# A change to a kernel

A Trainium2 kernel in raw Bass. Each change is traced through the code before it is run; then its result is given, and at the end why.

## The inputs

From the reference program:

~~~python
kernel_name = 'mk_decoder_postln_d2_seqx_r8_729a65'
~~~

The reference program's inputs, by name, type and shape:

~~~text
x: float32 [4, 256, 256]
itok_BxS_13_99985: int32 [4, 256]
ctx_2048: float32 [4, 256, 256]
itok_BxS_0_1023: int32 [4, 256]
L0_attn_Wq: float32 [256, 256]
L0_attn_Wk: float32 [256, 256]
L0_attn_Wv: float32 [256, 256]
L0_attn_Wo: float32 [256, 256]
L0_ffn_U: float32 [8, 256, 64]
L0_ffn_V: float32 [8, 64, 256]
L0_ffn_W1: float32 [256, 256]
L0_ffn_b1: float32 [256]
L0_ffn_W2: float32 [256, 8]
L0_ffn_b2: float32 [8]
L1_attn_proj_in_w: float32 [256, 256]
L1_attn_proj_in_b: float32 [256]
L1_attn_proj_out_w: float32 [256, 256]
L1_attn_proj_out_b: float32 [256]
L1_attn_A: float32 [256, 16]
L1_attn_B_w: float32 [16, 256]
L1_attn_C_w: float32 [256, 16]
L1_attn_D_param: float32 [256]
L1_xattn_W_kvc: float32 [256, 64]
L1_xattn_W_dq: float32 [256, 96]
L1_xattn_W_uq: float32 [96, 2048]
L1_xattn_W_qr: float32 [96, 1024]
L1_xattn_W_uk: float32 [64, 2048]
L1_xattn_W_kr: float32 [64, 64]
L1_xattn_W_uv: float32 [64, 2048]
L1_xattn_W_o: float32 [2048, 256]
L1_ffn_gate_w: float32 [16, 256]
L1_ffn_w_gate: float32 [16, 176, 256]
L1_ffn_w_up: float32 [16, 176, 256]
L1_ffn_w_down: float32 [16, 256, 176]
~~~

## The kernel

This version passes the check below. Parts that the changes do not touch are left out, as marked.

~~~python
def build(nc, d, out):
    import numpy as np
    from concourse import mybir
    from contextlib import ExitStack
    f32, f32r, bf16 = mybir.dt.float32, mybir.dt.float32r, mybir.dt.bfloat16
    i32, u16 = mybir.dt.int32, mybir.dt.uint16
    ALU = mybir.AluOpType
    ACT = mybir.ActivationFunctionType
    AX = mybir.AxisListType.X
    B, S, D = 4, 256, 256
    P = 128
    T = B * S
    NT = T // P
    DC = D // P
    HALF = 512
    NH = 16
    NPAIR = NH // 2
    PAD = 32
    HD0 = 16
    EPS = 1e-5
    QC, KVC = 96, 64
    MLA_SCALE = float((128 + 64) ** -0.5)
    ST = 16
# ... lines 24 to 28 left out
    NEG = -float(np.frombuffer(np.uint32(np.float32(1e30).view(np.uint32) & 0xFFFF0000).tobytes(), np.float32)[0])
    LATQ = 5
# ... lines 31 to 39 left out
    with ctx:
# ... lines 41 to 43 left out
        def sem(name):
            if name not in sems:
                sems[name] = ctx.enter_context(nc.semaphore(name))
            return sems[name]
        x_tok = sb("x_tok", [P, NT, D])
        xT = sb("xT", [P, DC, T])
        A = sb("A", [P, 16384])
        parts = sb("parts", [P, 10752], f32r)
        C = sb("C", [P, 8192])
        ctxT = sb("ctxT", [P, B, DC, 256])
        probs = sb("probs", [P, 5, 2, 256])
        probsT = sb("probsT", [P, 2, 2, 2, 256])
        ident = sb("ident", [P, P])
# ... lines 57 to 69 left out
        small = sb("small", [P, 12, 128])
# ... lines 71 to 78 left out
        rope = sb("rope", [P, 2, 2, HD0])
        seg_i = sb("seg_i", [P, NT], i32)
        seg_f = sb("seg_f", [P, NT])
        top8 = sb("top8", [P, NT, 8])
        psum = ctx.enter_context(nc.psum_tensor("psum", [P, 8, 512], f32))
        bank = [psum[:, i, :] for i in range(8)]
        def view(t, at, shape, dt=None):
            n = 1
            for k in shape[1:]:
                n *= k
            v = t[0:shape[0], at:at + n]
            if len(shape) == 3:
                v = v.rearrange("p (a b) -> p a b", a=shape[1])
            if len(shape) == 4:
                v = v.rearrange("p (a b c) -> p a b c", a=shape[1], b=shape[2])
            return v
        ctx_flat = ctxT[:, :, :, :].rearrange("p b c t -> p (b c t)")
        mask_m = ctx_flat[:, 0:1024].bitcast(bf16).rearrange("p (i k) -> p i k", i=NT)
        tab_qc = ctx_flat[:, 1024:1280]
        tab_qs = ctx_flat[:, 1280:1536]
        reset = ctx_flat[:, 1536:1664]
        distance = ctx_flat[:, 1664:1920]
# ... lines 101 to 130 left out
        free_P = probs[:, :, :, :].rearrange("p a b c -> p (a b c)")
        pinT = view(free_T, 0, [P, DC, D])
        poutT = view(free_T, 512, [P, DC, D])
        Cw2 = view(free_T, 1024, [P, DC, P])
        hid0 = view(A, 0, [P, 8, T])
        silu0 = probs[:, 0:4].rearrange("p r a b -> p r (a b)")
        h1T = view(A, 0, [P, DC, T])
        bc_s = view(A, 2048, [P, 2, HALF])
        vxa = view(A, 4096, [P, 4, T])
        xpT = view(A, 0, [P, DC, T])
# ... lines 141 to 147 stand in the diff
        om = view(A, 0, [P, NPAIR, T])
        keys_a = view(C, 0, [P, T])
        keys_b = view(C, 1024, [P, T])
        kv_tok = view(C, 2048, [P, NT, KVC])
        wqr_raw = view(C, 3584, [QC, NPAIR, P])
        wqr_swp = view(C, 4608, [QC, NPAIR, P])
        w_dq = view(C, 5632, [P, DC, QC])
        w_kvc = view(C, 5824, [P, DC, P])
# ... lines 156 to 158 left out
        iota4 = view(C, 6848, [P, 256])
        ropes = view(C, 7104, [P, 2, 512])
        wqr_raw_parts = view(parts, 0, [QC, 2, NPAIR, P])
        wqr_swp_parts = view(parts, 2048, [QC, 2, NPAIR, P])
        qk_parts = view(parts, 4096, [QC, 2, NPAIR, P])
        qc_parts = view(parts, 6144, [QC, 2, T])
# ... lines 165 to 171 left out
        QC_AT, X_AT = len(SPLIT0), len(SPLIT0) + 2
# ... lines 173 to 195 left out
        def loaded(eng, *names):
            for g in sorted({GROUP[n] for n in names}):
                eng.wait_ge(sem(g), 16 * len(LOADS[g]))
        def scan_unit(n):
            return n // 4 % 4, n // 16, n % 4
        SCAN_UNITS = 2 * ST
        def scale_tokens(eng, n, tiles, scale_op, done):
# ... lines 203 to 208 left out
            for i in tiles:
                at = ST * (4 * half + i) + 4 * q + j
# ... lines 211 to 218 left out
        def copy_probs(eng, n, v, causal_keys, copy, which):
            g, kcs = v // 2, 1 + v % 2 if causal_keys else 2
            G = g // AT_ONCE[n]
# ... lines 222 to 224 left out
            src = bank[2 + v % 2][:, 0:kcs * 256].rearrange("p (k j q) -> p k j q", k=kcs, j=2)
            copy(pT_slot(n, g)[:, 0:kcs, :, (v % 2) * P:(v % 2 + 1) * P], src
                 ).then_inc(sem(n + "pT" + which), 1)
        def group_at(n, step):
            G, r = divmod(step, 2 * AT_ONCE[n])
            return G if r == 0 and 0 <= G < B * NPAIR // AT_ONCE[n] else None
        def oct_at(o):
            return o // 2, 2 * (o % 2)
        def keys_of(b, kt):
            return slice(b * S + kt * P, b * S + (kt + 1) * P)
        def row_maxima(o, qt, groups):
# ... lines 236 to 245 stand in the diff
            return bank[(4 if i < 4 else 6) + i % 2][:, 0:D]
        block = ctx.enter_context(nc.Block())
        @block.sync
        def _(sp):
            def load(name, dst, src=None):
                sp.dma_start(dst, d[name] if src is None else src).then_inc(sem(GROUP[name]), 16)
            def load_x(k, cols):
                sp.dma_start(xT[:, :, cols], d["xT"][:, :, cols]).then_inc(sem(f"ld_xT{k}"), 16)
# ... lines 254 to 295 left out
            sp.wait_ge(sem("k_tok"), 1)
# ... lines 297 to 309 left out
        def _(pe):
            mm = pe.matmul
            def product3(o, left, right, first, last):
                for n, (l, r) in enumerate(((0, 0), (1, 0), (0, 1))):
                    ins = mm(o, left[l], right[r], start=first and n == 0, stop=last and n == 2,
                             skip_group_check=True)
                return ins
            def ln_transposes(k, half):
                for q in (2 * half, 2 * half + 1):
                    pe.wait_ge(sem("ln_x"), 8 * k + 2 * q + 2)
                    if q >= 2:
                        pe.wait_ge(sem("ln_xT"), 4 * k + q - 1)
# ... lines 322 to 328 stand in the diff
                for i in tiles:
                    if i >= 2:
                        pe.wait_ge(sem("ln_r"), 8 * k + i - 1)
                    emit(i, bank[6 + i % 2][:, 0:D]).then_inc(sem("fin"), 1)
            def close(k, emit):
                final(k, range(7), emit)
                ln_transposes(k, 0)
# ... lines 336 to 341 left out
            def attention(n, scores, apply, causal_keys, ring, filler=None):
                U = 2 * B * NPAIR
                for u in range(U + LAG[n] + 2 + 2 * AT_ONCE[n]):
# ... lines 345 to 361 left out
                    G = group_at(n, u - LAG[n] - 1 - 2 * AT_ONCE[n])
# ... lines 363 to 368 left out
            def turn(i):
# ... lines 370 to 372 left out
                for w in range(2):
                    for c in range(4):
                        at = NH * PAD * w + c * P
# ... lines 376 to 378 left out
            def heads_of_tile(i):
                if i % 2 == 0:
                    pe.wait_ge(sem("operand_lo"), (2, 5, 6, 7)[i // 2])
                if i >= 2:
                    pe.wait_ge(sem("rope_read"), i - 1)
                for dc in range(DC):
                    if i == 0 and dc == 1:
                        pe.wait_ge(sem("operand_lo"), 3)
# ... lines 387 to 390 left out
                    pe.wait_ge(sem("operand_lo"), 4)
# ... lines 392 to 429 left out
            def apply0(o):
                b, c0 = oct_at(o)
                pe.wait_ge(sem("a0_cut"), 2 * (o + 1))
                for cc in range(2):
                    for kt in range(2):
                        probs_of = expT0[o % 2] if kt == 0 else expT1[o % 2]
                        queries = (2 - kt) * P
                        for g in range(4):
                            at = (2 * g + cc) * queries
# ... lines 439 to 523 left out
                pe.wait_ge(sem("ln_xT"), 2 * (half + 1))
# ... lines 525 to 538 left out
                    pe.wait_ge(sem("ln_xT"), 4 + 2 * (half + 1))
# ... lines 540 to 548 left out
            def mixing(k):
# ... lines 550 to 553 left out
                for i in range(4):
                    for j in range(2):
                        at = 8 * (4 * half + i) + 2 * c + j
# ... lines 557 to 560 left out
            def fold(f):
# ... lines 562 to 564 left out
                for p in range(4 * f, 4 * f + 4) if f < 2 else range(2 * f - 4, 2 * f - 2):
                    for j in range(2):
                        h = 2 * p + j
                        if f < 2:
                            at = (p % 4) * P + (1 - j) * KVC
# ... lines 570 to 605 left out
            def in_proj(half):
                pe.wait_ge(sem("ln_xT"), 8 + 2 * (half + 1))
                for c in range(DC):
                    proj(bank[4 * half + c][:, :], pinT, c * P, half).then_inc(sem("s_xp"), 1)
            def step_sizes(half):
                pe.wait_ge(sem("s_xpT"), 2 * (half + 1))
                o = bank[(2, 7)[half]]
                for i in range(4):
                    at = (4 * half + i) * P
# ... lines 615 to 618 left out
            def tokens_back(half):
                for w in range(2):
                    o = bank[((3, 0), (4, 5))[half][w]]
                    for i in range(2):
                        at = (4 * half + 2 * w + i) * P
# ... lines 624 to 627 left out
            def transposes3(n):
                for name in ("s_scaled_a", "s_scaled_p"):
                    pe.wait_ge(sem(name), n + 1)
                for c in range(DC):
                    m = 2 * n + c
                    if m >= 4:
                        pe.wait_ge(sem("s_scan"), m - 3)
# ... lines 635 to 638 left out
            def state_sums(G):
                q, half = G % 4, G // 4
                pe.wait_ge(sem("s_scan"), 8 * (G + 1))
                for c in range(DC):
                    for j in range(4):
                        last = mm(bank[6 + half][32 * j:32 * j + 32, :], zsel[:, q, :], hs[:, G % 2, c, j, :],
                                  start=(q == 0 and c == 0), stop=(q == 3 and c == 1), skip_group_check=True)
                last.then_inc(sem("s_z"), 1)
            def outputs(half):
# ... lines 648 to 654 stand in the diff
                    last = mm(out3_bank(i), xpT[:, c, i * P:(i + 1) * P], poutT[:, c, :],
                              start=(c == 0), stop=(c == DC - 1))
                return last
            def key_latents(half):
                for c in range(DC):
                    last = mm(bank[4 + half][:, :], w_kvc[:, c, :],
# ... lines 661 to 672 stand in the diff
                    pe.wait_ge(sem("k_tokT"), 1)
                else:
                    pe.wait_ge(sem("k_latT"), 4)
                if half:
                    pe.wait_ge(sem("kr_out"), r + 1)
                mm(bank[5 - r][:, :], w_kr[:, r, :], keys_b[0:KVC, half * HALF:(half + 1) * HALF],
                   start=True, stop=True).then_inc(sem("k_rope"), 1)
# ... lines 680 to 688 stand in the diff
            tokens_back(0)
            ln_transposes(2, 1)
            in_proj(1)
            pe.wait_ge(sem("s_soft"), 1)
            pe.wait_ge(sem("x_p"), 2)
            for n in range(SCAN_UNITS):
# ... lines 695 to 717 left out
                    key_ropes(1, 1)
                if n == 18:
                    pe.wait_ge(sem("kr_out"), 4)
# ... lines 721 to 752 stand in the diff
                    pe.wait_ge(sem("q_add"), NPAIR * b + p + 1)
                    pe.wait_ge(sem("q_lat"), NPAIR * b + p + 1)
                o3 = o[:, :].rearrange("p (j k) -> p j k", j=2)
                for j in range(2):
                    last = mm(o3[:, j, :], qm[:, query_slot(NPAIR * b + p) + j, qt * P:(qt + 1) * P],
                              (keys_a, keys_b)[j][:, b * S:(b + 1) * S], start=True, stop=True,
                              skip_group_check=True)
                return last
            def apply4(g, o):
                b = g // 8
                for kc in range(2):
                    for j in range(2):
                        last = mm(o[KVC * j:KVC * j + KVC, 0:S], kv_tok[:, 2 * b + kc, :],
# ... lines 766 to 781 stand in the diff
            pe.wait_ge(sem("a4_oT"), B * NPAIR)
            def out4(i, o):
                for p in range(NPAIR):
                    last = mm(o, om[:, p, i * P:(i + 1) * P], vo_fold[:, p, :], start=(p == 0),
                              stop=(p == NPAIR - 1))
# ... lines 787 to 789 left out
            def gate_up(k):
                c, half = k // 2, k % 2
                hh = slice(half * HALF, (half + 1) * HALF)
# ... lines 793 to 796 left out
                for w, name in enumerate(("m_g", "m_u")):
                    if k == 1 and w == 1:
                        pe.wait_ge(sem("m_sub"), 1)
                    for dc in range(DC):
                        at = (DC * w + dc) * P
# ... lines 802 to 817 left out
            for half in range(2):
                if half:
                    ln_transposes(4, 1)
                pe.wait_ge(sem("ln_xT"), 16 + 2 * half + 2)
# ... lines 822 to 827 left out
                pe.wait_ge(sem("operand_lo"), X_AT + half + 1)
# ... lines 829 to 834 left out
            pe.wait_ge(sem("ln_r"), 32 + NT)
# ... lines 836 to 846 left out
        def _(dve):
            tt, ts, stt, cp = dve.tensor_tensor, dve.tensor_scalar, dve.scalar_tensor_tensor, dve.tensor_copy
            chain = [0]
            def link(ins):
                chain[0] += 1
                ins.then_inc(sem("dve_chain"), 1)
                dve.wait_ge(sem("dve_chain"), chain[0])
# ... lines 854 to 861 left out
                    ).then_inc(sem("ln_r"), 1)
                dve.wait_ge(sem("ln_r"), 8 * k + i + 1)
                link(dve.bn_stats(stats[:, i, :], x_tok[:, i, :]))
                dve.bn_aggr(meanvar[:, i, :], stats[:, i, :]).then_inc(sem("ln_v"), 1)
            def normalise(k, i):
                dve.wait_ge(sem("ln_v"), 8 * k + i + 1)
                dve.wait_ge(sem("ln_rstd"), 2 * k + i // 4 + 1)
                ts(x_tok[:, i, :], x_tok[:, i, :], meanvar[:, i, 0:1], rstd[:, i:i + 1],
                   ALU.subtract, ALU.mult).then_inc(sem("ln_x"), 1)
# ... lines 871 to 893 left out
            def split(n, row):
                src = small[:, row, :].rearrange("p (i w) -> p i w", w=16)
# ... lines 896 to 934 left out
                tt(both[:, 1], whole, both[:, 0].bitcast(f32), ALU.subtract).then_inc(sem("operand_lo"), 1)
# ... lines 936 to 1013 left out
            for k in range(16):
                half = k // 8
                dve.wait_ge(sem("r_silu"), k + 1)
                tt(hid0[:, k % 8, half * HALF:(half + 1) * HALF], silu0[:, k % 4, :], bank[k % 4][:, :],
                   ALU.mult).then_inc(sem("r_mul"), 1)
# ... lines 1019 to 1022 left out
            for k in range(8):
# ... lines 1024 to 1026 left out
                tt(vxa[:, c, half * HALF:(half + 1) * HALF], bc_s[:, k % 2, :], bank[(2 + k) % 4][:, :],
                   ALU.mult).then_inc(sem("f_vx"), 1)
            norm(2, 1.0, fin_bank)
            dve.wait_ge(sem("decayed"), 1)
            def step_done(half):
                cols = slice(64 * half, 64 * (half + 1))
                dve.wait_ge(sem("s_soft"), half + 1)
                tt(small[:, 3, cols], small[:, 2, cols], small[:, 1, cols], ALU.add).then_inc(sem("s_delta"), 1)
            def scan(m):
                n, c = m // 2, m % 2
                q, half, j = scan_unit(n)
                G = n // 4
                if G >= 2 and n % 4 == 0 and c == 0:
                    dve.wait_ge(sem("s_z"), G - 1)
                dve.wait_ge(sem("s_uT"), m + 1)
                for b in range(2):
                    at = slice(b * S, (b + 1) * S)
# ... lines 1044 to 1046 left out
                last.then_inc(sem("s_scan"), 1)
            def merge(half):
                for c in range(DC):
                    dve.wait_ge(sem("s_y"), 2 * half + c + 1)
                    x = xpT[:, c, half * HALF:(half + 1) * HALF]
                    y = bank[(4, 2)[half] + c][:, :]
                    stt(x, x, vecs[:, 2, c:c + 1], y, ALU.mult, ALU.add).then_inc(sem("s_yT"), 1)
            def residual3(i):
                dve.wait_ge(sem("x_bias"), i + 1)
                residual(3, i, 2.0, out3_bank)
# ... lines 1057 to 1064 stand in the diff
                   ).then_inc(sem("x_p"), 1)
            step_done(0)
            for m in range(2 * SCAN_UNITS):
                n = m // 2
                scan(m)
                if m == 13:
                    step_done(1)
                if m == 37:
                    merge(0)
# ... lines 1074 to 1119 stand in the diff
            link(softmax_small("m_", bank[3][:, 0:128].rearrange("p (i w) -> p i w", w=16), 16, 3))
            sc3 = small[:, 3, :].rearrange("p (i w) -> p i w", w=16)
            r3 = lambda r: small[:, r, :].rearrange("p (i w) -> p i w", w=16)
            for i in range(NT):
                last = dve.max(top8[:, i, :], sc3[:, i, :])
            link(last)
# ... lines 1126 to 1136 left out
            def low_part(k):
                dve.wait_ge(sem("m_hi"), k + 1)
                tt(hid_parts[:, k % HID, 1, :], hid1[:, k % 2, :], hid_parts[:, k % HID, 0, :].bitcast(f32),
                   ALU.subtract).then_inc(sem("m_lo"), 1)
# ... lines 1141 to 1157 left out
            for i in range(NT):
                dve.wait_ge(sem("fin"), 5 * NT + i // 2 * 2 + 2)
                stt(x_tok[:, i, :], x_tok[:, i, :], 1.0,
                    bank[4 + i // 2][:, (i % 2) * D:(i % 2 + 1) * D], ALU.mult, ALU.add
                    ).then_inc(sem("ln_r"), 1)
            for i in range(NT):
                dve.wait_ge(sem("ln_r"), 40 + i + 1)
                link(dve.bn_stats(stats[:, i, :], x_tok[:, i, :]))
                dve.bn_aggr(meanvar[:, i, :], stats[:, i, :]).then_inc(sem("ln_v"), 1)
            for i in range(NT):
                dve.wait_ge(sem("ln_v"), 40 + i + 1)
                dve.wait_ge(sem("ln_rstd"), 10 + i // 4 + 1)
                ts(x_tok[:, i, :], x_tok[:, i, :], meanvar[:, i, 0:1], rstd[:, i:i + 1],
                   ALU.subtract, ALU.mult).then_inc(sem("ln_x"), 1)
        @block.scalar
        def _(act):
            af = act.activation
# ... lines 1175 to 1181 stand in the diff
                U = 2 * B * NPAIR
                for u in range(U + LAG[n] + 3 + 2 * AT_ONCE[n]):
                    v = u - LAG[n] - 1
                    if 0 <= v < U and v % 2 == 0:
                        copy_probs(act, n, v, causal_keys, lambda o, i: af(o, i, ACT.Copy), "a")
# ... lines 1187 to 1199 left out
                    G = group_at(n, u - LAG[n] - 2 - 2 * AT_ONCE[n])
                    if G is not None:
                        act.wait_ge(sem(n + "av"), G + 1)
                        dst, src = out_of(G)
                        af(dst, src, ACT.Copy).then_inc(sem(n + "oT"), 1)
                    if extra:
                        extra(u)
            for name, whole, both in SPLIT0:
# ... lines 1208 to 1211 left out
                af(both[:, 0], whole, ACT.Copy).then_inc(sem("operand_hi"), 1)
# ... lines 1213 to 1218 left out
            for i in range(NT):
# ... lines 1220 to 1226 left out
                if i == 3:
                    loaded(act, "decay")
                    af(decay[:, :, :], decay[:, :, :], ACT.Sigmoid).then_inc(sem("decayed"), 1)
                    act.wait_ge(sem("decayed"), 1)
                    af(veps[:, 0:1], decay[:, 0, 0:1], ACT.Exp)
            def half_of_rows(o):
                act.wait_ge(sem("a0_s1"), o + 1)
                af(row_copy, psum[:, 2:4, :], ACT.Copy).then_inc(sem("a0_half"), 1)
# ... lines 1235 to 1240 left out
            for o in range(OCTS):
# ... lines 1242 to 1244 left out
                for pair in (1, 0):
                    exponentials(expT0, o, 2 * S, pair).then_inc(sem("a0_exp0"), 1)
                act.wait_ge(sem("a0_k1"), o + 1)
                exponentials(expT1, o, S, 1).then_inc(sem("a0_exp1"), 1)
                if o + 1 < OCTS:
                    act.wait_ge(sem("a0_qmT"), o + 2)
                exponentials(expT1, o, S, 0).then_inc(sem("a0_exp1"), 1)
# ... lines 1252 to 1256 left out
            for k in range(16):
# ... lines 1258 to 1262 left out
                af(silu0[:, k % 4, :], bank[k % 4][:, :], ACT.Silu).then_inc(sem("r_silu"), 1)
# ... lines 1264 to 1273 left out
            af(small[:, 1, 0:64], small[:, 0, 0:64], ACT.Exp).then_inc(sem("f_e"), 1)
            for f in range(6):
                act.wait_ge(sem("fold"), f + 1)
                o = bank[6 + f % 2]
                if f < 2:
                    af(qk_fold[:, 4 * f:4 * f + 4, :], o[0:QC, :].rearrange("p (a b) -> p a b", a=4),
                       ACT.Copy, scale=MLA_SCALE).then_inc(sem("fold_out"), 1)
                else:
                    af(vo_fold[:, 2 * f - 4:2 * f - 2, :], o[:, :].rearrange("p (a b) -> p a b", a=2),
                       ACT.Copy).then_inc(sem("fold_out"), 1)
            for k in range(8):
# ... lines 1285 to 1287 left out
                af(bc_s[:, k % 2, :], bank[6 + k % 2][:, :], ACT.Copy).then_inc(sem("f_bc_s"), 1)
# ... lines 1289 to 1294 left out
            def softplus(half):
# ... lines 1296 to 1299 left out
                af(three(0), pre, ACT.Abs).then_inc(sem("s_sp"), 1)
                af(three(2), pre, ACT.Relu)
                act.wait_ge(sem("s_sp"), 2 * half + 1)
                af(small[:, 0, cols], small[:, 0, cols], ACT.Exp, scale=-1.0).then_inc(sem("s_sp"), 1)
                act.wait_ge(sem("s_sp"), 2 * half + 2)
# ... lines 1305 to 1311 stand in the diff
                act.wait_ge(sem("k_lat"), half + 1)
                af(keys_b[0:64, hh], bank[4 + half][0:64, :], ACT.Copy).then_inc(sem("k_latT"), 1)
                af(keys_a[64:128, hh], bank[4 + half][64:128, :], ACT.Copy).then_inc(sem("k_latT"), 1)
            def ropes_out(half, r):
                act.wait_ge(sem("k_rope"), 2 * half + r + 1)
                if half:
                    act.wait_ge(sem("k_add"), 2)
# ... lines 1319 to 1326 stand in the diff
            for n in range(SCAN_UNITS):
                scale_tokens(act, n, (0, 1), lambda o, i, a: af(o, i, ACT.Copy, scale=a), "s_scaled_a")
                if n == 1:
                    projected(1)
                if n == 2:
                    for w in range(2):
                        act.wait_ge(sem("s_xp_t"), 3 + w)
                        af(x_p[:, 4 + 2 * w:6 + 2 * w, :], bank[4 + w][:, :].rearrange("p (i d) -> p i d", i=2),
                           ACT.Copy).then_inc(sem("x_p"), 1)
# ... lines 1336 to 1341 left out
                if n == 7:
                    act.wait_ge(sem("k_tok"), 1)
                    af(kv_tok, bank[4][:, :].rearrange("p (i c) -> p i c", i=NT), ACT.Copy).then_inc(sem("k_tokT"), 1)
# ... lines 1345 to 1350 left out
                if n == 16:
                    ropes_out(1, 1)
                if n == 18:
# ... lines 1354 to 1378 stand in the diff
                act.wait_ge(sem("ln_xT"), 16 + 2 * half + 2)
                hh = slice(half * HALF, (half + 1) * HALF)
                af(x_parts[:, 0, :, hh], xT[:, :, hh], ACT.Copy).then_inc(sem("operand_hi"), 1)
            act.wait_ge(sem("m_sub"), 1)
            af(small[:, 1, :], small[:, 0, :], ACT.Exp).then_inc(sem("m_e"), 1)
            def silu(k):
# ... lines 1385 to 1387 left out
                af(silu1[:, k % 2, :], bank[k % 2][:, :], ACT.Silu).then_inc(sem("m_silu"), 1)
            def high_part(k):
# ... lines 1390 to 1392 left out
                af(hid_parts[:, k % HID, 0, :], hid1[:, k % 2, :], ACT.Copy).then_inc(sem("m_hi"), 1)
# ... lines 1394 to 1408 left out
        def _(pool):
            step = [0]
            def link(ins):
                step[0] += 1
                ins.then_inc(sem("pool_chain"), 1)
                pool.wait_ge(sem("pool_chain"), step[0])
            def rstd_of(k, halves=(0, 1)):
                for half in halves:
                    s = slice(4 * half, 4 * half + 4)
                    pool.wait_ge(sem("ln_v"), 8 * k + 4 * half + 4)
                    link(pool.tensor_scalar(veps[:, s], meanvar[:, s, 1], EPS, 1.0, ALU.add, ALU.mult))
                    pool.tensor_tensor(rstd[:, s], veps[:, s], minus_half[:, s], ALU.pow
                                       ).then_inc(sem("ln_rstd"), 1)
# ... lines 1422 to 1438 left out
            for i in range(NT):
                pool.wait_ge(sem("rope_read"), i + 1)
                straight, swapped = (t.rearrange("p (h w) -> p h w", w=HD0) for t in turned[i % 2])
                pool.tensor_tensor(heads[:, i, :, 0:HD0], straight, swapped, ALU.add).then_inc(sem("roped"), 1)
# ... lines 1443 to 1450 left out
            for k in range(16):
                half, e = k // 8, k // 2 % 4
                hh = slice(half * HALF, (half + 1) * HALF)
# ... lines 1454 to 1465 left out
            both_parts(qk_parts, qk_fold[:, :, :]).then_inc(sem("q_split"), 1)
            rstd_of(2)
            def biased(i):
                pool.wait_ge(sem("ln_t"), 8 + i // 2 + 1)
                pool.tensor_tensor(x_tok[:, i, :], x_tok[:, i, :], half_bias, ALU.add).then_inc(sem("x_bias"), 1)
            def rotate_keys(half):
                pool.wait_ge(sem("kr_out"), 2 * half + 2)
                for r in range(2):
                    raw_r = ropes[:, r, :].rearrange("p (b s) -> p b s", b=2)
                    last = pool.tensor_tensor(raw_r, raw_r, bc((tab_kc, tab_ks)[r], 2), ALU.mult)
                link(last)
                hh = slice(half * HALF, (half + 1) * HALF)
                pool.tensor_tensor(keys_a[0:64, hh], ropes[0:64, 0, :], ropes[0:64, 1, :], ALU.add
                                   ).then_inc(sem("k_add"), 1)
                pool.wait_ge(sem("k_add"), 2 * half + 1)
# ... lines 1481 to 1486 stand in the diff
                if n == 2:
                    loaded(pool, "half_bias")
                    link(pool.tensor_scalar(half_bias, half_bias, 0.5, 1.0, ALU.mult, ALU.mult))
                if 2 <= n < 10:
                    biased(n - 2)
                if n == 12:
                    loaded(pool, "tab_kc", "tab_ks")
                    rotate_keys(0)
                if n == 18:
                    both_parts(wqr_raw_parts, wqr_raw).then_inc(sem("q_split"), 1)
                if n == 19:
# ... lines 1498 to 1522 stand in the diff
                pool.wait_ge(sem(f"ld_raw{c % RAW}"), 16 * (c // RAW + 1))
                for words, both, r in ((slice(0, GU), gu_parts, c % 2),
                                       (slice(GU, GU + DN), down_parts, c % 3)):
                    if both is gu_parts and c >= 2:
                        pool.wait_ge(sem("m_u"), 2 * c - 2)
                    if both is down_parts and c >= 3:
# ... lines 1529 to 1534 left out
            for half in range(2):
                rstd_of(4, (half,))
                hh = slice(half * HALF, (half + 1) * HALF)
                pool.wait_ge(sem("operand_hi"), X_AT + half + 1)
                pool.tensor_tensor(x_parts[:, 1, :, hh], xT[:, :, hh], x_parts[:, 0, :, hh].bitcast(f32),
                                   ALU.subtract).then_inc(sem("operand_lo"), 1)
# ... lines 1541 to 1543 left out
def laid_out(x):
# ... lines 1545 to 1550 left out
    X = a["x"].reshape(1024, 256)
# ... lines 1552 to 1597 left out
    o["w_kvc"] = chunks(np.tile(a["L1_xattn_W_kvc"], (1, 2)))
# ... lines 1599 to 1608 left out
    o["iota4"] = np.tile(np.arange(256, dtype=f) + 4, (128, 1))
# ... lines 1610 to 1629 left out
~~~

## The check

Each version is built for the chip and then run in the instruction-level simulator with its race detector on. The run must end, and the outputs must be finite and agree with the reference within bounds. A version can fail by a data race, a semaphore race, a deadlock, NaN or inf, wrong values, a read of memory that it has not written, or a refusal by the build. The simulator fills memory that was never written with NaN and refuses most reads of bytes that still belong to an earlier tile.

## Change 1, to the kernel above

~~~diff
--- before.py
+++ after.py
@@ -141,7 +141,7 @@
         x_p = view(A, 2048, [P, NT, D])
         hs = view(A, 4096, [P, 2 * DC * 4, 2 * S]).rearrange("p (h c j) t -> p h c j t", h=2, c=DC)
         scaled = view(A, 12288, [P, 4, 1024]).rearrange("p r (i d) -> p r i d", i=4)
-        zT = view(free_P, 0, [P, 2, HALF])
+        zT = [view(free_P, 0, [P, HALF]), view(C, 3584, [P, HALF])]
         half_bias = view(free_P, 1024, [P, D])
         zsel = view(C, 2560, [P, 4, 32])
         qm = view(A, 8192, [P, 2 * NH, S])
@@ -236,10 +236,15 @@
             b, c0 = oct_at(o)
             q = qk_tok[:, 2 * b + qt, 0:NH * PAD].rearrange("p (c g w) -> p g c w", c=4, g=4)
             return q[:, groups, c0:c0 + 2, HD0]
-        FIRST = 3
-        QUERIES_AT = {2 * (n - FIRST) + 1: n for n in range(FIRST, B * NPAIR)}
+        FIRST = 4
+        QUERIES_AT = {2 * (n - FIRST) + 4: n for n in range(FIRST, B * NPAIR)}
+        TURNS_AT, LATENTS_AT = 9, 13
         def q_banks(n):
-            return (bank[(6, 0, 1)[n]], bank[(5, 4, 5)[n]]) if n < FIRST else (bank[7], bank[LATQ])
+            return bank[(6, 4)[n % 2] if n < FIRST else 7], bank[LATQ]
+        def latent_bank(half):
+            return bank[(4, 7)[half]]
+        def ln_bank(k, q):
+            return bank[(4, 5, 7, 5)[q] if k == 3 else 4 + q % 2]
         def query_slot(n):
             return NH * ((n // NPAIR + 1) % 2) + 2 * (n % NPAIR)
         def out3_bank(i):
@@ -322,7 +327,7 @@
                     for j in range(2):
                         for c in range(DC):
                             o = (2 * j + c) * P
-                            last = pe.transpose(bank[4 + q % 2][:, o:o + P],
+                            last = pe.transpose(ln_bank(k, q)[:, o:o + P],
                                                 x_tok[:, 2 * q + j, c * P:(c + 1) * P], ident[:, :])
                     last.then_inc(sem("ln_t"), 1)
             def final(k, tiles, emit):
@@ -648,7 +653,7 @@
                 pe.wait_ge(sem("s_zT"), half + 1)
                 for c in range(DC):
                     o = bank[(4, 2)[half] + c]
-                    mm(o[:, :], Cw2[:, c, :], zT[:, half, :], start=True, stop=True).then_inc(sem("s_y"), 1)
+                    mm(o[:, :], Cw2[:, c, :], zT[half], start=True, stop=True).then_inc(sem("s_y"), 1)
             def out3(i, o):
                 pe.wait_ge(sem("s_yT"), 2 * (i // 4 + 1))
                 for c in range(DC):
@@ -661,12 +666,10 @@
                               ctxT[:, 2 * half:2 * half + 2, c, :], start=(c == 0), stop=(c == DC - 1))
                 last.then_inc(sem("k_lat"), 1)
             def latents_by_token():
-                pe.wait_ge(sem("k_latT"), 2)
+                pe.wait_ge(sem("k_latT"), 4)
                 for i in range(NT):
-                    for c in range(DC):
-                        last = mm(bank[4][:, KVC * i:KVC * i + KVC],
-                                  ctxT[:, i // 2, c, (i % 2) * P:(i % 2 + 1) * P], w_kvc[:, c, 0:KVC],
-                                  start=(c == 0), stop=(c == DC - 1))
+                    last = pe.transpose(bank[4][:, KVC * i:KVC * i + KVC], keys_b[0:KVC, i * P:(i + 1) * P],
+                                        ident[0:KVC, 0:KVC])
                 last.then_inc(sem("k_tok"), 1)
             def key_ropes(half, r):
                 if r:
@@ -680,9 +683,21 @@
             def query_latents(half):
                 pe.wait_ge(sem("ln_xT"), 12 + 2 * (half + 1))
                 for c in range(DC):
-                    last = mm(bank[4 + 2 * half][0:QC, :], w_dq[:, c, :], xT[:, c, half * HALF:(half + 1) * HALF],
+                    last = mm(latent_bank(half)[0:QC, :], w_dq[:, c, :], xT[:, c, half * HALF:(half + 1) * HALF],
                               start=(c == 0), stop=(c == DC - 1))
                 last.then_inc(sem("qc"), 1)
+            def query_pair(n):
+                rhs = [qc_parts[:, r, n // NPAIR * S:(n // NPAIR + 1) * S] for r in range(2)]
+                p = n % NPAIR
+                rope, lat = q_banks(n)
+                if n:
+                    pe.wait_ge(sem("q_lat"), n)
+                if n >= 2:
+                    pe.wait_ge(sem("q_mul"), n if n > FIRST else n - 1)
+                left = lambda w: [w[:, r, p, :] for r in range(2)]
+                product3(rope[:, 0:S], left(wqr_raw_parts), rhs, True, True)
+                product3(rope[:, S:2 * S], left(wqr_swp_parts), rhs, True, True).then_inc(sem("q_rope"), 1)
+                product3(lat[:, 0:S], left(qk_parts), rhs, True, True).then_inc(sem("q_l"), 1)
             in_proj(0)
             step_sizes(0)
             pe.wait_ge(sem("s_xpT"), 2)
@@ -721,32 +736,42 @@
                     outputs(0)
                 if n == 20:
                     final(3, (0, 1), out3)
-                if n == 22:
+                if n == 21:
                     final(3, (2, 3), out3)
-                if n == 26:
+                if n == 25:
                     ln_transposes(3, 0)
-                if n == 28:
+                if n == 27:
                     query_latents(0)
-            state_sums(7)
-            pe.wait_ge(sem("q_split"), 3)
-            pe.wait_ge(sem("operand_lo"), QC_AT + 1)
-            def query_pair(n):
-                rhs = [qc_parts[:, r, n // NPAIR * S:(n // NPAIR + 1) * S] for r in range(2)]
-                p = n % NPAIR
-                rope, lat = q_banks(n)
-                if n == 2 * NPAIR:
+                if n == 29:
+                    pe.wait_ge(sem("q_split"), 3)
+                    pe.wait_ge(sem("operand_lo"), QC_AT + 1)
+                if n >= 29:
+                    query_pair(n - 29)
+            query_pair(3)
+            def next_queries(u):
+                n = QUERIES_AT.get(u)
+                if u == 1:
+                    state_sums(7)
+                    outputs(1)
+                if u in (2, 3):
+                    if u == 2:
+                        pe.wait_ge(sem("q_mul"), 3)
+                    final(3, (2 * u, 2 * u + 1), out3)
+                if u == min(QUERIES_AT):
+                    pe.wait_ge(sem("ln_r"), 8 * 3 + NT)
+                if u == TURNS_AT:
+                    pe.wait_ge(sem("q_mul"), QUERIES_AT[u - 1] + 1)
+                    pe.wait_ge(sem("q_lat"), QUERIES_AT[u - 1] + 1)
+                    ln_transposes(3, 1)
+                if u == TURNS_AT + 1:
+                    pe.wait_ge(sem("ln_xT"), 4 * 3 + 4)
+                if u == LATENTS_AT:
+                    pe.wait_ge(sem("q_mul"), QUERIES_AT[u - 1] + 1)
+                    query_latents(1)
+                if u == LATENTS_AT + 1:
                     pe.wait_ge(sem("operand_lo"), QC_AT + 2)
-                if n >= 2:
-                    ahead = 1 if n >= FIRST else 2
-                    pe.wait_ge(sem("q_mul"), n + 1 - ahead)
-                    pe.wait_ge(sem("q_lat"), n + 1 - ahead)
-                left = lambda w: [w[:, r, p, :] for r in range(2)]
-                product3(rope[:, 0:S], left(wqr_raw_parts), rhs, True, True)
-                product3(rope[:, S:2 * S], left(wqr_swp_parts), rhs, True, True).then_inc(sem("q_rope"), 1)
-                product3(lat[:, 0:S], left(qk_parts), rhs, True, True).then_inc(sem("q_l"), 1)
-            def next_queries(u):
-                if u in QUERIES_AT:
-                    query_pair(QUERIES_AT[u])
+                if n is not None:
+                    query_pair(n)
             def scores4(u, o):
                 b, p, qt = u // 16, u // 2 % 8, u % 2
                 if qt == 0:
@@ -766,16 +791,7 @@
                                   probsT[:, g % 2, kc, j, :], start=(kc == 0), stop=(kc == 1),
                                   skip_group_check=True)
                 return last
-            query_pair(0)
-            outputs(1)
-            query_pair(1)
-            pe.wait_ge(sem("q_mul"), 1)
-            final(3, range(4, NT), out3)
-            query_pair(2)
-            pe.wait_ge(sem("q_lat"), 3)
-            ln_transposes(3, 1)
-            query_latents(1)
-            pe.wait_ge(sem("q_mul"), 3)
+            pe.wait_ge(sem("s_scan"), 2 * SCAN_UNITS - 2)
             pe.wait_ge(sem("k_add"), 4)
             pe.wait_ge(sem("k_tokT"), 1)
             attention("a4_", scores4, apply4, False, (0, 1), next_queries)
@@ -1057,8 +1073,15 @@
             def query_low(half):
                 hh = slice(half * HALF, (half + 1) * HALF)
                 dve.wait_ge(sem("operand_hi"), QC_AT + half + 1)
-                tt(qc_parts[:, 1, hh], bank[4 + 2 * half][0:QC, :], qc_parts[:, 0, hh].bitcast(f32), ALU.subtract
+                tt(qc_parts[:, 1, hh], latent_bank(half)[0:QC, :], qc_parts[:, 0, hh].bitcast(f32), ALU.subtract
                    ).then_inc(sem("operand_lo"), 1)
+            def rotate_pair(n):
+                rope = q_banks(n)[0]
+                dve.wait_ge(sem("q_rope"), n + 1)
+                if n >= 2:
+                    dve.wait_ge(sem("q_add"), n - 1)
+                tt(ropes[:, n % 2, 0:S], rope[:, 0:S], tab_qc, ALU.mult)
+                tt(ropes[:, n % 2, S:2 * S], rope[:, S:2 * S], tab_qs, ALU.mult).then_inc(sem("q_mul"), 1)
             for w in range(2):
                 dve.wait_ge(sem("s_xp_t"), w + 1)
                 cp(x_p[:, 2 * w:2 * w + 2, :], bank[(3, 0)[w]][:, :].rearrange("p (i d) -> p i d", i=2)
@@ -1074,46 +1097,33 @@
                 if m == 41:
                     residual3(0)
                     residual3(1)
-                if m == 45:
+                if m == 43:
                     residual3(2)
                     residual3(3)
-                if m == 49:
+                if m == 47:
                     for i in range(4):
                         normalise(3, i)
-                if m == 59:
+                if m == 57:
                     query_low(0)
-            loaded(dve, "iota4", "seg")
-            link(cp(seg_f[:, :], seg_i[:, :]))
-            dve.wait_ge(sem("k_tok"), 1)
-            def window_mask(i):
-                link(ts(distance, iota4, seg_f[:, i:i + 1], None, ALU.subtract))
-                link(tt(distance, distance, distance, ALU.mult))
-                ts(mask_m[:, i, :], distance, 16.0, NEG, ALU.is_gt, ALU.mult).then_inc(sem("mask"), 1)
-                dve.wait_ge(sem("mask"), i + 1)
-            def rotate_pair(n):
-                rope = q_banks(n)[0]
-                dve.wait_ge(sem("q_rope"), n + 1)
-                if n >= 2:
-                    dve.wait_ge(sem("q_add"), n - 1)
-                tt(ropes[:, n % 2, 0:S], rope[:, 0:S], tab_qc, ALU.mult)
-                tt(ropes[:, n % 2, S:2 * S], rope[:, S:2 * S], tab_qs, ALU.mult).then_inc(sem("q_mul"), 1)
+                    loaded(dve, "tab_qc", "tab_qs")
+                if m in (60, 62):
+                    rotate_pair((m - 60) // 2)
             def rotate_next(u):
                 if u in QUERIES_AT:
                     rotate_pair(QUERIES_AT[u])
-                if u % 16 in (10, 12) and u < 16 * (B - 1):
-                    window_mask(2 * (u // 16) + 2 + u % 16 // 12)
-            loaded(dve, "tab_qc", "tab_qs")
-            window_mask(0)
-            rotate_pair(0)
-            merge(1)
-            rotate_pair(1)
-            for i in range(4, NT):
-                residual3(i)
+                if u == 1:
+                    merge(1)
+                if u in (2, 3):
+                    for i in (2 * u, 2 * u + 1):
+                        residual3(i)
+                if u == 5:
+                    for i in range(4, NT):
+                        normalise(3, i)
+                if u == LATENTS_AT:
+                    query_low(1)
             rotate_pair(2)
-            for i in range(4, NT):
-                normalise(3, i)
-            window_mask(1)
-            query_low(1)
+            rotate_pair(3)
+            dve.wait_ge(sem("mask"), NT)
             attention("a4_", False, (0, 1), rotate_next)
             norm(4, 1.0, fin_bank)
             dve.wait_ge(sem("m_lg"), 1)
@@ -1175,7 +1185,7 @@
             def ln_out(k, half):
                 for q in (2 * half, 2 * half + 1):
                     act.wait_ge(sem("ln_t"), 4 * k + q + 1)
-                    src = bank[4 + q % 2][:, :].rearrange("p (i c t) -> p i c t", i=2, c=2)
+                    src = ln_bank(k, q)[:, :].rearrange("p (i c t) -> p i c t", i=2, c=2)
                     dst = xT[:, :, q * 2 * P:(q + 1) * 2 * P].rearrange("p c (i t) -> p i c t", i=2)
                     af(dst, src, ACT.Copy).then_inc(sem("ln_xT"), 1)
             def attention(n, causal_keys, ring, out_of, extra=None):
@@ -1305,7 +1315,9 @@
                 af(small[:, 1, cols], small[:, 0, cols], ACT.Ln, bias=1.0).then_inc(sem("s_soft"), 1)
             def sums_out(half):
                 act.wait_ge(sem("s_z"), 4 * (half + 1))
-                af(zT[:, half, :], bank[6 + half][:, :], ACT.Copy
+                if half:
+                    act.wait_ge(sem("q_split"), 2)
+                af(zT[half], bank[6 + half][:, :], ACT.Copy
                    ).then_inc(sem("s_zT"), 1)
             def latents_out(half):
                 hh = slice(half * HALF, (half + 1) * HALF)
@@ -1319,8 +1331,14 @@
                 af(ropes[:, r, :], bank[5 - r][:, :], ACT.Copy).then_inc(sem("kr_out"), 1)
             def query_high(half):
                 act.wait_ge(sem("qc"), half + 1)
-                af(qc_parts[:, 0, half * HALF:(half + 1) * HALF], bank[4 + 2 * half][0:QC, :], ACT.Copy
+                af(qc_parts[:, 0, half * HALF:(half + 1) * HALF], latent_bank(half)[0:QC, :], ACT.Copy
                    ).then_inc(sem("operand_hi"), 1)
+            def latent_pair(n):
+                lat = q_banks(n)[1]
+                at = query_slot(n)
+                act.wait_ge(sem("q_l"), n + 1)
+                af(qm[0:64, at + 1, :], lat[0:64, 0:S], ACT.Copy)
+                af(qm[64:128, at, :], lat[64:128, 0:S], ACT.Copy).then_inc(sem("q_lat"), 1)
             projected(0)
             ln_out(2, 1)
             softplus(0)
@@ -1354,25 +1372,25 @@
                     sums_out(0)
                 if n == 27:
                     ln_out(3, 0)
-                if n == 29:
+                if n == 20:
+                    af(small[:, 0, 0:1], small[:, 1, 0:1], ACT.Exp)
+                if n == 28:
                     query_high(0)
+                if n >= 30:
+                    latent_pair(n - 30)
+            latent_pair(2)
+            latent_pair(3)
             sums_out(1)
-            def latent_pair(n):
-                lat = q_banks(n)[1]
-                at = query_slot(n)
-                act.wait_ge(sem("q_l"), n + 1)
-                af(qm[0:64, at + 1, :], lat[0:64, 0:S], ACT.Copy)
-                af(qm[64:128, at, :], lat[64:128, 0:S], ACT.Copy).then_inc(sem("q_lat"), 1)
             def latent_next(u):
                 if u in QUERIES_AT:
                     latent_pair(QUERIES_AT[u])
+                if u == TURNS_AT:
+                    ln_out(3, 1)
+                if u == LATENTS_AT:
+                    query_high(1)
             def out_of4(g):
                 b, p = g // 8, g % 8
                 return om[:, p, b * S:(b + 1) * S], bank[(4, 6)[g % 2]][:, 0:S]
-            for n in range(FIRST):
-                latent_pair(n)
-            ln_out(3, 1)
-            query_high(1)
             attention("a4_", False, (0, 1), out_of4, latent_next)
             for half in range(2):
                 ln_out(4, half)
@@ -1481,6 +1499,19 @@
                 pool.tensor_tensor(keys_b[64:128, hh], ropes[64:128, 0, :], ropes[64:128, 1, :], ALU.add
                                    ).then_inc(sem("k_add"), 1)
                 pool.wait_ge(sem("k_add"), 2 * half + 2)
+            def window_mask(i):
+                link(pool.tensor_scalar(distance, iota4, seg_f[:, i:i + 1], 1.0, ALU.subtract, ALU.mult))
+                link(pool.tensor_tensor(distance, distance, distance, ALU.mult))
+                pool.tensor_scalar(mask_m[:, i, :], distance, 16.0, NEG, ALU.is_gt, ALU.mult).then_inc(sem("mask"), 1)
+                pool.wait_ge(sem("mask"), i + 1)
+            def add_pair(n):
+                at = query_slot(n)
+                pool.wait_ge(sem("q_mul"), n + 1)
+                link(pool.tensor_tensor(qm[0:64, at, :], ropes[0:64, n % 2, 0:S],
+                                        ropes[0:64, n % 2, S:2 * S], ALU.add))
+                pool.tensor_tensor(qm[64:128, at + 1, :], ropes[64:128, n % 2, 0:S],
+                                   ropes[64:128, n % 2, S:2 * S], ALU.add).then_inc(sem("q_add"), 1)
+                pool.wait_ge(sem("q_add"), n + 1)
             for n in range(SCAN_UNITS):
                 scale_tokens(pool, n, (2, 3), lambda o, i, a: pool.tensor_scalar(o, i, a, 1.0, ALU.mult, ALU.mult),
                              "s_scaled_p")
@@ -1498,25 +1529,25 @@
                     rotate_keys(1)
                 if n == 22:
                     both_parts(wqr_swp_parts, wqr_swp).then_inc(sem("q_split"), 1)
-                if n == 25:
+                if n == 24:
                     rstd_of(3, (0,))
-            def add_pair(n):
-                at = query_slot(n)
-                pool.wait_ge(sem("q_mul"), n + 1)
-                link(pool.tensor_tensor(qm[0:64, at, :], ropes[0:64, n % 2, 0:S],
-                                        ropes[0:64, n % 2, S:2 * S], ALU.add))
-                pool.tensor_tensor(qm[64:128, at + 1, :], ropes[64:128, n % 2, 0:S],
-                                   ropes[64:128, n % 2, S:2 * S], ALU.add).then_inc(sem("q_add"), 1)
-                pool.wait_ge(sem("q_add"), n + 1)
+                if n == 7:
+                    loaded(pool, "iota4", "seg")
+                    link(pool.tensor_copy(seg_f[:, :], seg_i[:, :]))
+                    pool.wait_ge(sem("k_tok"), 1)
+                if n % 2 and 7 <= n < 7 + 2 * NT:
+                    window_mask((n - 7) // 2)
+                if n == 31:
+                    add_pair(0)
             def add_next(u):
                 if u in QUERIES_AT:
                     if u:
                         pool.wait_ge(sem("a4_norm"), u)
                     add_pair(QUERIES_AT[u])
-            add_pair(0)
-            add_pair(1)
-            rstd_of(3, (1,))
-            add_pair(2)
+                if u == 4:
+                    rstd_of(3, (1,))
+            for n in range(1, FIRST):
+                add_pair(n)
             attention("a4_", False, add_next)
             def split_weights(c):
                 w = raw[c % RAW]
~~~

### Trace

1. The hunks in order.
 - `zT` becomes two views: probs floats 0..511, and `C` 3584..4095.
 - `FIRST`=4; `QUERIES_AT` maps u=4,6,8,... to n=4,5,6,...; new `q_banks`, `latent_bank`, `ln_bank`.
 - `ln_transposes` and `ln_out` use `ln_bank`.
 - `latents_by_token` becomes PE transposes of `keys_b`, after `k_latT` 4.
 - `query_latents`, `query_high` and `query_low` use banks 4 and 7.
 - PE: finals, turns and pairs 0..2 move into the scan loop; `state_sums(7)`, `outputs(1)`, finals 4..7, `ln_transposes(3,1)` and `query_latents(1)` move into attention.
 - DVE: residuals, merge and rotations follow; the mask work leaves.
 - ACT: an Exp on `small` at n==20; pairs 0 and 1 at n=30,31; `sums_out(1)` waits `q_split` 2.
 - Pool: masks on odd n 7..21, `add_pair(0)` at n=31, `rstd_of(3,(1,))` at u=4.

2. `zT[1]` lies over `wqr_raw` (3584..4607). Could it destroy weights still being split? `q_split` counts the qk split (1), n==18 `wqr_raw_parts` (2), n==22 `wqr_swp_parts` (3). `act.wait_ge(sem("q_split"), 2)` stands before the write, so the raw weights are already read. The view has two dims, 128x512, and `zT[half]` fits the matmul.

3. `latents_by_token`: `keys_b[0:64]` is written by `latents_out` from bank rows 0..63, and `w_kvc` is tiled twice, so those rows are the latents. Two increments per half make 4 the count for all writes and for the reading of bank 4. Each transpose takes 64x128 to 128x64 with a 64x64 identity, fp32, and the eight fill 512 columns of bank 4. Is `latents_out(1)` issued before ACT waits `k_tok` at n==7, and `key_latents(1)` before this on PE? Those call sites are left out; nothing printed contradicts it.

4. The masks move earlier over `ctxT`. Pool waits `k_tok`, which follows `k_latT` 4, which follows both `key_latents` products, the readers of `ctxT`. `mask_m` (0..1023), the tables (1024..1535) and `distance` (1664..1919) are disjoint. `link` separates the chained ops, the cross-core hazard the Trainium skill describes for Pool does not arise as each op keeps its partitions, and the `mask` wait guards reuse of `distance`. All operands are in SBUF, legal for Pool. Eight masks at n=7,9,...,21; DVE waits `mask` 8. Closed.

5. Scan loop timing. PE n=20 issues finals 0,1; n=21 waits `ln_r` 25 from DVE m=41 (needs transposes of n=20, already issued). DVE m=43 needs finals 2,3 from n=21. DVE m=47 waits `ln_rstd` 7, from Pool n=24, which waits `ln_v` 28 from m=43. PE n=25 turns in banks 4,5, free because `ln_x` follows the residual reads. ACT n=27 copies; PE n=27 writes bank 4 after `ln_xT` 14; ACT n=28, DVE m=57 (n=28) subtracts; PE n=29 waits that. No cycle.

6. Pairs 0..3. n=29: banks 6 and 5; bank 6 was emptied by `sums_out(0)`. n=30: bank 4 rope, after `operand_lo` shows both latent readers done; `q_lat` 1 from ACT n=30, which waits `q_l` 1 from n=29. n=31: `q_lat` 2, `q_mul` 1 (DVE m=60). Pair 3: `q_lat` 3, `q_mul` 2 (m=62). DVE `rotate_pair(2)` needs `q_add` 1 from Pool n=31; `rotate_pair(3)` needs `q_add` 2. PE needs ACT and Pool scaling of 30 and 31, which precede the pair work in each iteration. It drains.

7. Does `qm` overwrite live data in `A`? Pair 0 uses slots 16,17, offset 12288, inside `scaled`. With four slots of 1024, pairs 0,1 lie over slot 0 (n=28), pairs 2,3 over slot 1 (n=29). `q_l` 1 comes from n=29, after the transposes of 28, and `q_l` 3 from n=31, after those of 29. The Trainium skill states that matmuls complete in program order, so this closes, taking slot n%4 as the depth suggests. Pairs 8.. lie over the odd half of `hs`, read by `state_sums(7)` at u=1; pair 8 comes at u=12.

8. Banks 0..3 at the start of attention. Scores need 0,1: the last scan transposes there are m=60,61, and `s_scan` >= 62 covers both. `outputs(1)` writes 2,3 after `state_sums(7)` waited `s_scan` 64. Next, PE at u=2 waits `s_yT` 4, so merge has read 2,3 before any probability transpose from u=2 on.

9. Start of attention as a cycle? ACT stops in `sums_out(1)` until `s_z` 8, made at PE u=1. PE reaches u=1 with scores 0 and 1 in fresh banks, needing `q_add` 1 and `q_lat` 1, both earlier. ACT resumes. u=2 takes bank 6 after `q_mul` 3, bank 7 after `s_zT` 2. u=3 finals 6,7 wait `ln_r` 29 and 30, from DVE u=2. u=4 waits `ln_r` 32, so bank 7 is free for pair 4.

10. u=5: DVE normalises 4..7 after `ln_rstd` 8 from Pool u=4, behind `a4_norm` 4 and `q_mul` 5; the latter is DVE u=4. The producer of `a4_norm` is left out. u=9: PE waits `q_mul` 7 and `q_lat` 7, then turns into banks 7 and 5; u=10 waits `ln_xT` 16. u=13: `q_mul` 9, bank 7; u=14 waits `operand_lo` QC_AT+2. Pair 16, the first to read half 1, comes at u=28. These close.

11. `poutT` and `Cw2` lie in `free_T`, whose definition is left out; by name it may be `probsT`. The last reader is out3 at u=3. ACT's first `copy_probs` follows PE's transposes at u=LAG, also left out; five `probs` slots suggest a LAG of 3 or 4. `om` writes start one apply later still, u=LAG+1+2*AT_ONCE or above, so `xpT` is read by then.

12. ACT's Exp at n==20 writes `small[:,0,0:1]` from row 1. Row 0's values were consumed by Ln, row 1's by `step_done`; ACT's later waits on scan results come after `s_delta`. The next printed use is the m_ softmax in a later layer. Harmless.

13. Every printed move keeps its guard, the rotations into `ropes` included (`q_split` 3 comes after `rotate_keys(1)`). The riskiest new access is ACT's write of `qm` over `scaled` during the scan, closed by `act.wait_ge(sem("q_l"), n + 1)`. What remains is the unseen LAG against `poutT` at u=3, a possible race only. The forecast is a pass.

Verdict before the run: it passes the check (chance of passing: 70 in 100).

### Result

The version passed the check. It also gave the right result on a Trainium2 chip.

## Why change 1 passed

A near version failed with a data race:

~~~text
RaceCondition: Single-core race (core 0)
WRITE(probs) without proper synchronization with prior op READ(probs) which is DVE instruction #384, but this WRITE is only synchronized with DVE instructions through #376.
Prior Instruction I-5373 : DVE TensorReduce wait:S[a4_masked]>=2 out=[dt.float32@neg_max_set+2:[[12, 128], [1, 2]]] in=[dt.float32@probs_set+512:[[2560, 128], [256, 2], [1, 256]]] op=AluOpType.max axis=AxisListType.X negate=True  update:S[a4_max]++1
Current Instruction I-7091 : ACT Activation wait:S[s_z]>=8 out=[dt.float32@probs_set+512:[[2560, 128], [1, 512]]] in=[dt.float32@psum_set+3584:[[4096, 128], [1, 512]], 0, 1, 0] func=ActivationFunctionType.Copy  update:S[s_zT]++1
~~~

From that version to this one:

~~~diff
--- before.py
+++ after.py
@@ -142,5 +142,5 @@
         hs = view(A, 4096, [P, 2 * DC * 4, 2 * S]).rearrange("p (h c j) t -> p h c j t", h=2, c=DC)
         scaled = view(A, 12288, [P, 4, 1024]).rearrange("p r (i d) -> p r i d", i=4)
-        zT = view(free_P, 0, [P, 2, HALF])
+        zT = [view(free_P, 0, [P, HALF]), view(C, 3584, [P, HALF])]
         half_bias = view(free_P, 1024, [P, D])
         zsel = view(C, 2560, [P, 4, 32])
@@ -654,5 +654,5 @@
                 for c in range(DC):
                     o = bank[(4, 2)[half] + c]
-                    mm(o[:, :], Cw2[:, c, :], zT[:, half, :], start=True, stop=True).then_inc(sem("s_y"), 1)
+                    mm(o[:, :], Cw2[:, c, :], zT[half], start=True, stop=True).then_inc(sem("s_y"), 1)
             def out3(i, o):
                 pe.wait_ge(sem("s_yT"), 2 * (i // 4 + 1))
@@ -1316,5 +1316,7 @@
             def sums_out(half):
                 act.wait_ge(sem("s_z"), 4 * (half + 1))
-                af(zT[:, half, :], bank[6 + half][:, :], ACT.Copy
+                if half:
+                    act.wait_ge(sem("q_split"), 2)
+                af(zT[half], bank[6 + half][:, :], ACT.Copy
                    ).then_inc(sem("s_zT"), 1)
             def latents_out(half):
~~~

The place that could most easily break is the second half of `zT`. After this change `state_sums(7)` runs inside attention at u=1, so ACT's `sums_out(1)` writes `zT[1]` while the softmax already uses `probs`.

The near version kept `zT = view(free_P, 0, [P, 2, HALF])`. Its half 1 is `probs` floats 512..1023, and slot 1 of `probs` (2 x 256 floats) is exactly that range. The message names the pair: I-5373, DVE's max over `probs_set+512`, and I-7091, ACT's copy of bank 7 (`psum_set+3584`) to `probs_set+512`. ACT waited only `s_z` >= 8. That count is reached by PE after the scans, so it orders ACT behind DVE's scan work (through #376), not behind the later max (#384).

The passing version puts `zT[1]` at `C` 3584..4095, the first half of `wqr_raw`. No printed line of the softmax uses those bytes. Their earlier reader is Pool's `both_parts(wqr_raw_parts, wqr_raw)` at n==18, and `act.wait_ge(sem("q_split"), 2)` orders ACT after it. The deciding rule, that a write must be synchronized with another engine's earlier read of the same bytes, comes from the message. `zT[0]` stays in `probs`; its write, inside the scan loop, precedes the attention.

The trace in hindsight. The forecast was right. Step 2 decided it: it found the old reader of `C` 3584..4095 and the wait for it. It did not say why `zT[1]` had to leave `probs`, which the near run shows.

Step 11 is loose: the values of LAG and AT_ONCE are on left-out lines. The start of the `om` writes relative to them is printed, in ACT's `G = group_at(n, u - LAG[n] - 2 - 2 * AT_ONCE[n])`. The pass settles its doubt about `poutT` at u=3 in the simulator, and the chip gave the right result.

Steps 3, 7 and 10 also rested on unseen lines: the call sites of `key_latents` and `latents_out`, the slot choice in `scale_tokens`, and the producer of `a4_norm`. Step 1 misdescribes one move: finals 0..3 and `ln_transposes(3, 0)` already stood in PE's scan loop, where finals 2,3 and the turns only come earlier; of the work it names, only pairs 0..2 move into the loop.

To carry over. When a change moves a producer into a later phase, check each scratch view it writes against what that phase keeps in the same bytes, and check that the wait covers the last reader there, not just the data's own producer.
